# A change to a kernel

A Trainium2 kernel in Tile for eight cores. Each change is traced through the code before it is run; then its result is given, and at the end why.

## The inputs

From the reference program:

~~~python
kernel_name = 'mk_flamingo_gated_d2_seqx_r2_9564f7'
~~~

The reference program's inputs, by name, type and shape, before any split over the cores:

~~~text
x: bfloat16 [2, 1024, 512]
ctx_512: bfloat16 [2, 2048, 256]
g_xattn: bfloat16 [2]
g_ffn: bfloat16 [2]
L0_xattn_Wk: bfloat16 [512, 512]
L0_xattn_bk: bfloat16 [512]
L0_xattn_Wq: bfloat16 [512, 512]
L0_xattn_bq: bfloat16 [512]
L0_xattn_Wv: bfloat16 [512, 512]
L0_xattn_bv: bfloat16 [512]
L0_xattn_Wck: bfloat16 [256, 512]
L0_xattn_bck: bfloat16 [512]
L0_xattn_Wcq: bfloat16 [512, 512]
L0_xattn_bcq: bfloat16 [512]
L0_xattn_Wcv: bfloat16 [256, 512]
L0_xattn_bcv: bfloat16 [512]
L0_xattn_Wp: bfloat16 [512, 512]
L0_xattn_bp: bfloat16 [512]
L0_ffn_Ws: bfloat16 [512, 8]
L0_ffn_bs: bfloat16 [8]
L0_ffn_W1: bfloat16 [8, 512, 2048]
L0_ffn_b1: bfloat16 [8, 2048]
L0_ffn_W2: bfloat16 [8, 2048, 512]
L0_ffn_b2: bfloat16 [8, 512]
L1_xattn_Wq: bfloat16 [512, 512]
L1_xattn_bq: bfloat16 [512]
L1_xattn_Wk: bfloat16 [256, 512]
L1_xattn_bk: bfloat16 [512]
L1_xattn_Wv: bfloat16 [256, 512]
L1_xattn_bv: bfloat16 [512]
L1_xattn_Wo: bfloat16 [512, 512]
L1_xattn_bo: bfloat16 [512]
L1_ffn_Wr: bfloat16 [512, 8]
L1_ffn_W1: bfloat16 [8, 512, 2048]
L1_ffn_b1: bfloat16 [8, 2048]
L1_ffn_W2: bfloat16 [8, 2048, 512]
L1_ffn_b2: bfloat16 [8, 512]
~~~

## The kernel

This version passes the check below.

~~~python
import concourse.bass as bass
from concourse import mybir
from concourse.kernels.custom_comms.mesh import tile_mesh_allgather_device, tile_mesh_alltoall_device
BF = mybir.dt.bfloat16
F32 = mybir.dt.float32
I32 = mybir.dt.int32
ACTF = mybir.ActivationFunctionType
OP = mybir.AluOpType
AX = mybir.AxisListType
RG = [list(range(8))]
ALL = ("core_a", "core_b", "hbm")
HG = ("core_b", "hbm")
SCALE = 1.0 / (32.0 ** 0.5)
EPS = 1e-5
PE, ACT = mybir.EngineType.PE, mybir.EngineType.Activation
NSUB = 32
NROUND = 5
BOUND = 1e18
def input_shard_spec():
    spec = {"x": ("core_a", None, None), "ctx_512": ("core_a", None, None)}
    for n in ("Wk", "Wq", "Wv", "Wck", "Wcq", "Wcv"):
        spec["L0_xattn_" + n] = (None, HG)
    for n in ("bk", "bq", "bv", "bck", "bcq", "bcv"):
        spec["L0_xattn_" + n] = (HG,)
    for l in ("L0", "L1"):
        spec[l + "_ffn_W1"] = (ALL, None, None)
        spec[l + "_ffn_W2"] = (ALL, None, None)
        spec[l + "_ffn_b1"] = (ALL, None)
        spec[l + "_ffn_b2"] = (ALL, None)
    return spec
class K:
    pass
def kernel(tc, ins, outs):
    nc = tc.nc
    s = K()
    s.tc, s.nc, s.ins = tc, nc, ins
    order = tc.manual_schedule(engines={PE, ACT})
    with tc.sbuf_pool(name="perm", bufs=1) as perm, tc.psum_pool(name="ps", bufs=1) as ps, order:
        s.perm, s.ps, s.out = perm, ps, outs[0]
        s.res = perm.tile([128, 2, 512], F32, name="res")
        with tc.sbuf_pool(name="kv1", bufs=1) as kv1:
            s.kv1 = kv1
            s.k1T = kv1.tile([128, 4, 2048], BF, name="k1T")
            s.v1 = kv1.tile([128, 16, 512], BF, name="v1")
            s.spare = []
            with tc.sbuf_pool(name="a0", bufs=1) as a0:
                attn0(s, a0)
            with tc.sbuf_pool(name="m0", bufs=1) as m0:
                moe(s, m0, 0, 256, ACTF.Gelu_apprx_tanh)
            with tc.sbuf_pool(name="a1", bufs=1) as a1:
                attn1(s, a1)
        with tc.sbuf_pool(name="m1", bufs=1) as m1:
            moe(s, m1, 1, 512, ACTF.Gelu)
def bank(s, n):
    if n % 4 < 2:
        return psum(s, "S", [128, 2, 512], bufs=2)[:, 0, :]
    return psum(s, "YD"[n % 4 - 2], [128, 512])[:]
def idle_work(s, n):
    for _ in range(min(n, len(s.spare))):
        s.spare.pop(0)()
def keep_warm(s, n):
    if n:
        t = psum(s, "Y", [128, 512])
    for _ in range(n):
        s.nc.tensor.matmul(t[:], lhsT=s.ones[:, 0:128], rhs=s.ones[:], start=True, stop=True)
def psum(s, tag, shape, dt=F32, bufs=1):
    return s.ps.tile(shape, dt, name=tag, tag=tag, bufs=bufs)
def band(s, name, dt, fill, op, keep, dims=(128,), step=1):
    nc = s.nc
    t = s.perm.tile([128, *dims], dt, name=name)
    nc.gpsimd.memset(t[:], keep)
    pat = [[step, dims[0]]] + [[0, d] for d in dims[1:]]
    nc.gpsimd.affine_select(out=t[:], in_=t[:], compare_op=op, fill=fill, base=0, pattern=pat, channel_multiplier=-1)
    return t
URGENT = ("L0_xattn_bq", "L0_xattn_bk", "L0_xattn_bcq", "L0_xattn_bck", "L0_xattn_bv", "L0_xattn_bcv")
LATER = ("L0_xattn_bp", "L1_xattn_bo", "L1_xattn_bq", "L1_xattn_bk", "L1_xattn_bv", "L0_ffn_b1", "L1_ffn_b1")
def bias_rows(s, names, eng, nm):
    rows = s.perm.tile([56, 128], BF, name="brows" + nm)
    at = {}
    r = 0
    for n in names:
        a = s.ins[n]
        a = a[0] if "b1" in n else a[:]
        c = a.shape[0] // 128
        eng.dma_start(out=rows[r : r + c, :], in_=a.rearrange("(n p) -> n p", p=128))
        at[n] = r
        r += c
    return rows, r, at
def bias_cols(s, rows, r, at, nm):
    pb = psum(s, "m", [128, 64], BF, bufs=2)
    s.nc.tensor.transpose(pb[:, 0:r], rows[0:r, :], s.ident[0:r, 0:r])
    t = s.perm.tile([128, 56], F32, name="bT" + nm)
    s.nc.vector.tensor_copy(t[:, 0:r], pb[:, 0:r])
    for n in at:
        s.bcol[n] = (t, at[n])
def consts(s):
    nc, perm = s.nc, s.perm
    s.bcol = {}
    s.ones = perm.tile([128, 512], BF, name="ones")
    nc.vector.memset(s.ones[:], 1.0)
    s.ones_f = perm.tile([128, 128], F32, name="ones_f")
    nc.vector.memset(s.ones_f[:], 1.0)
    s.nhalf = perm.tile([128, 8], F32, name="nhalf")
    nc.vector.memset(s.nhalf[:], -0.5)
    s.dstep = perm.tile([128, NSUB - 1], F32, name="dstep")
    nc.vector.memset(s.dstep[:], -32.0)
    for lo, hi, d in ((1, 3, 2.0**-9), (3, 4, 2.0**-8), (5, 6, 2.0**-7), (9, 10, 2.0**-6), (17, 18, 2.0**-5)):
        nc.vector.memset(s.dstep[:, lo - 1 : hi - 1], -32.0 * (1.0 - d))
    s.ident = band(s, "ident", BF, 0.0, OP.is_equal, 1.0)
    s.causal = band(s, "causal", BF, 0.0, OP.is_ge, 3.0e38)
def small_loads(s):
    nc, perm, ins = s.nc, s.perm, s.ins
    s.late = bias_rows(s, LATER, nc.sync, "1")
    g = perm.tile([1, 4], BF, name="gates")
    nc.sync.dma_start(out=g[0:1, 0:2], in_=ins["g_xattn"][:].unsqueeze(0))
    nc.sync.dma_start(out=g[0:1, 2:4], in_=ins["g_ffn"][:].unsqueeze(0))
    s.g = g
    s.row = {}
    for n in ("L0_xattn_bp", "L1_xattn_bo", "L0_ffn_b2", "L1_ffn_b2", "L0_ffn_bs"):
        a = ins[n]
        d = a.shape[-1]
        t = perm.tile([1, d], BF, name="row_" + n)
        nc.sync.dma_start(out=t[:], in_=a[:] if len(a.shape) == 2 else a[:].unsqueeze(0))
        s.row[n] = t
def consts_late(s):
    nc, perm, ins = s.nc, s.perm, s.ins
    s.causalT = band(s, "causalT", BF, 3.0e38, OP.is_gt, -3.0e38)
    s.upper = band(s, "upper", BF, 0.0, OP.is_gt, 1.0)
    s.pick = band(s, "pick", BF, 0.0, OP.is_equal, 1.0, (16, 128))
    s.iota = perm.tile([128, 512], BF, name="iota")
    nc.gpsimd.iota(s.iota[:], pattern=[[1, 512]], base=-256, channel_multiplier=0, allow_small_or_imprecise_dtypes=True)
    s.kidx = perm.tile([128, 4], F32, name="kidx")
    nc.gpsimd.iota(s.kidx[:], pattern=[[128, 4]], base=-256, channel_multiplier=1, allow_small_or_imprecise_dtypes=True)
    s.cidx = perm.tile([128, NSUB - 1, 16], BF, name="cidx")
    nc.gpsimd.iota(s.cidx[:], pattern=[[1, NSUB - 1], [0, 16]], base=1, channel_multiplier=0, allow_small_or_imprecise_dtypes=True)
def gates(s):
    nc, perm = s.nc, s.perm
    gt = perm.tile([1, 4], F32, name="gt")
    nc.scalar.activation(gt[:], s.g[:], ACTF.Tanh)
    pg = psum(s, "m", [128, 4], F32, bufs=2)
    nc.tensor.matmul(pg[:], lhsT=s.ones_f[0:1, :], rhs=gt[:], start=True, stop=True)
    s.gate = perm.tile([128, 4], F32, name="gate")
    nc.vector.tensor_copy(s.gate[:], pg[:])
def bias(s, n, i=0):
    t, c = s.bcol[n]
    return t[:, c + i : c + i + 1]
def load_w(s, pool, n, kc, m, eng=None, tag=None):
    t = pool.tile([128, kc, m], BF, name="w_" + n, tag=tag or "w_" + n)
    a = s.ins[n]
    a = a[0] if len(a.shape) == 3 else a[:]
    (eng or s.nc.sync).dma_start(out=t[:], in_=a.rearrange("(c p) m -> p c m", p=128))
    return t
def ln_coef(s, pool, x, n, nm):
    nc = s.nc
    st = pool.tile([128, n, 6], F32, name="st" + nm)
    mv = pool.tile([128, n, 2], F32, name="mv" + nm)
    ve = pool.tile([128, n], F32, name="ve" + nm)
    rs = pool.tile([128, n], F32, name="rs" + nm)
    for i in range(n):
        nc.vector.bn_stats(st[:, i, :], x[:, i, :])
    for i in range(n):
        nc.vector.bn_aggr(mv[:, i, :], st[:, i, :])
    nc.vector.tensor_scalar_add(ve[:], mv[:, :, 1], EPS)
    nc.gpsimd.tensor_tensor(rs[:], ve[:], s.nhalf[:, 0:n], OP.pow)
    return mv, rs
def ln_stat(s, pool, i, nm):
    if i == 0:
        s.st = pool.tile([128, 2, 6], F32, name="st" + nm)
        s.mv = pool.tile([128, 2, 2], F32, name="mv" + nm)
        s.ve = pool.tile([128, 2], F32, name="ve" + nm)
        s.rs = pool.tile([128, 2], F32, name="rs" + nm)
    s.nc.vector.bn_stats(s.st[:, i, :], s.res[:, i, :])
    s.nc.vector.bn_aggr(s.mv[:, i, :], s.st[:, i, :])
    s.nc.vector.tensor_scalar_add(s.ve[:, i : i + 1], s.mv[:, i, 1:2], EPS)
    s.nc.gpsimd.tensor_tensor(s.rs[:, i : i + 1], s.ve[:, i : i + 1], s.nhalf[:, 0:1], OP.pow)
def router_weights(s, l, pool):
    nc = s.nc
    w, bn, ws = ((s.wp, "L0_xattn_bp", s.ws[0]), (s.wo1, "L1_xattn_bo", s.ws[1]))[l]
    wT = s.kv1.tile([128, 4, 512], BF, name=f"wT{l}", tag="wT")
    hl = s.perm.tile([128, 2, 4, 8], BF, name=f"hl{l}")
    k = s.perm.tile([128, 24], F32, name=f"rk{l}")
    s.router[l] = (hl, k)
    def turn(jp):
        t = psum(s, "m", [128, 2, 512], BF, bufs=2)
        for jj in range(2):
            for c in range(4):
                nc.tensor.transpose(t[:, jj, 128 * c : 128 * c + 128], w[:, c, 256 * jp + 128 * jj : 256 * jp + 128 * jj + 128], s.ident[:])
        (nc.scalar.copy if l else nc.vector.tensor_copy)(wT[:, 2 * jp : 2 * jp + 2, :], t[:])
    def mult():
        t = psum(s, "m", [128, 64], bufs=2)
        for c in range(4):
            for j in range(4):
                nc.tensor.matmul(t[:, 8 * c : 8 * c + 8], lhsT=wT[:, j, 128 * c : 128 * c + 128], rhs=ws[:, j, :], start=j == 0, stop=j == 3)
        bb = pool.tile([128, 4, 128], BF, name=f"bb{l}")
        bt, bc = s.bcol[bn]
        nc.vector.tensor_copy(bb[:], bt[:, bc : bc + 4].unsqueeze(2).broadcast_to([128, 4, 128]))
        for j in range(4):
            nc.tensor.matmul(t[:, 32:40], lhsT=s.ones[:, 0:128], rhs=ws[:, j, :], start=j == 0, stop=j == 3)
        for j in range(4):
            nc.tensor.matmul(t[:, 40:48], lhsT=bb[:, j, :], rhs=ws[:, j, :], start=j == 0, stop=j == 3)
        nc.tensor.matmul(t[:, 48:56], lhsT=s.ones[0:1, 0:128], rhs=s.row["L0_ffn_bs"][:], start=True, stop=True)
        nc.vector.tensor_copy(k[:], t[:, 32:56])
        hi = hl[:, 0, :, :].rearrange("p c e -> p (c e)")
        nc.vector.tensor_copy(hi, t[:, 0:32])
        nc.vector.tensor_tensor(hl[:, 1, :, :].rearrange("p c e -> p (c e)"), t[:, 0:32], hi, OP.subtract)
    return [lambda: turn(0), lambda: turn(1), mult]
def router_old(s, l, pool, parts):
    nc = s.nc
    xT = [pool.tile([128, 4, 256], BF, name=f"roT{l}{u}") for u in range(len(parts))]
    def turn(u):
        t = psum(s, "m", [128, 4, 256], BF, bufs=2)
        for i in range(2):
            for c in range(4):
                nc.tensor.transpose(t[:, c, 128 * i : 128 * i + 128], parts[u][:, i, 128 * c : 128 * c + 128], s.ident[:])
        nc.vector.tensor_copy(xT[u][:], t[:])
    def mult():
        t = psum(s, "m", [128, 2, 8], bufs=2)
        n = 4 * len(parts)
        for i in range(2):
            for q in range(n):
                nc.tensor.matmul(t[:, i, :], lhsT=xT[q // 4][:, q % 4, 128 * i : 128 * i + 128], rhs=s.ws[l][:, q % 4, :], start=q == 0, stop=q == n - 1)
        s.old = s.perm.tile([128, 2, 8], F32, name=f"old{l}")
        k = s.router[l][1]
        nc.vector.scalar_tensor_tensor(s.old[:], k[:, 8:16].unsqueeze(1).broadcast_to([128, 2, 8]), s.gate[:, l : l + 1], t[:], OP.mult, OP.add)
    return [lambda u=u: turn(u) for u in range(len(parts))] + [mult]
def router_raw(s, l, yT):
    nc = s.nc
    hl = s.router[l][0]
    t = psum(s, "m", [128, 2, 8], bufs=2)
    for i in range(2):
        for q in range(8):
            nc.tensor.matmul(t[:, i, :], lhsT=yT[:, q % 4, 128 * i : 128 * i + 128], rhs=hl[:, q // 4, q % 4, :], start=q == 0, stop=q == 7)
    s.raw = s.perm.tile([128, 2, 8], F32, name="raw")
    nc.vector.scalar_tensor_tensor(s.raw[:], t[:], s.gate[:, l : l + 1], s.old[:], OP.mult, OP.add)
def inverse(s, pool, d, nm, chk, then=None):
    nc = s.nc
    dT = pool.tile([128, 16, 32], F32, name="dT" + nm)
    nc.vector.transpose(dT[:].rearrange("p a b -> p (a b)"), d)
    r = pool.tile([128, 16], F32, name="rT" + nm)
    nc.vector.reciprocal(r[:], dT[:, :, 0])
    jk = pool.tile([128, 16], F32, name="jk" + nm)
    nc.vector.scalar_tensor_tensor(jk[:], dT[:, :, 0], 1.0, r[:], OP.mult, OP.max, accum_out=chk)
    if then is not None:
        then()
    rb = pool.tile([128, 16, 32], F32, name="rB" + nm)
    nc.vector.tensor_copy(rb[:], r[:].unsqueeze(2).broadcast_to([128, 16, 32]))
    rc = pool.tile([128, 512], F32, name="rc" + nm)
    nc.vector.transpose(rc[:], rb[:].rearrange("p a b -> p (a b)"))
    return rc
def guard_flag(s, P, chk, n):
    nc = s.nc
    jk = P.tile([128, n], F32, name="okj")
    ok = P.tile([128, 1], F32, name="ok")
    nc.vector.tensor_scalar(jk[:], chk[:], BOUND, 0.0, OP.is_le, OP.add, accum_out=ok[:])
    t = psum(s, "m", [128, 8], bufs=2)
    nc.tensor.matmul(t[0:1, 0:1], lhsT=ok[:], rhs=s.ones_f[:, 0:1], start=True, stop=True)
    flag = P.tile([1, 1], I32, name="flag")
    nc.vector.tensor_scalar(flag[:], t[0:1, 0:1], 128.0 * n - 0.5, None, OP.is_lt)
    return flag
def guard(s, flag, body):
    v = s.nc.values_load(flag[0:1, 0:1])
    with s.tc.If(v > 0, preferred_fallthrough_block=False):
        with s.tc.sbuf_pool(name="ex", bufs=1) as X:
            body(X)
def exact(s, P, srcs, outs, bcol):
    nc = s.nc
    hm = P.tile([128, 4], F32, name="xhm")
    hn = P.tile([128, 4], F32, name="xhn")
    nc.vector.memset(hm[:], 0.0)
    for h in range(4):
        nc.vector.memset(hm[32 * h : 32 * h + 32, h : h + 1], 1.0)
    nc.vector.tensor_scalar(hn[:], hm[:], -1.0, 1.0, OP.mult, OP.add)
    tbl = P.tile([128, 17], BF, name="xtbl")
    nc.vector.memset(tbl[:, 0:8], 3.0e38)
    nc.vector.memset(tbl[:, 8:17], -3.0e38)
    with s.tc.For_i(0, 32) as u:
        h, blk = u % 4, u // 4
        hs = P.tile([128, 2], F32, name="xhs")
        nc.vector.tensor_copy(hs[:, 0:1], hm[:, bass.ds(h, 1)])
        nc.vector.tensor_copy(hs[:, 1:2], hn[:, bass.ds(h, 1)])
        bt = P.tile([128, 1], F32, name="xbt")
        nc.vector.tensor_copy(bt[:], bcol(blk))
        yq = P.tile([128, 128], F32, name="xyq")
        for n, (qq, kk, vv, keys, diag) in enumerate(srcs):
            qm = P.tile([128, 128], BF, name="xqm")
            nc.vector.tensor_scalar(qm[:], qq[:, bass.ds(blk * 128, 128)], hs[:, 0:1], None, OP.mult)
            kk, vv = kk(blk), vv(blk)
            if diag:
                hl = P.tile([128, 2, 8], BF, name="xhl")
                nc.vector.tensor_copy(hl[:, 0, :], tbl[:, bass.ds(7 - blk, 8)])
                nc.vector.tensor_copy(hl[:, 1, :], tbl[:, bass.ds(8 - blk, 8)])
                mask = P.tile([128, 8, 128], BF, name="xmask")
                nc.vector.tensor_tensor(mask[:], s.causalT[:].unsqueeze(1).broadcast_to([128, 8, 128]), hl[:, 0, :].unsqueeze(2).broadcast_to([128, 8, 128]), OP.min)
                nc.vector.tensor_tensor(mask[:], mask[:], hl[:, 1, :].unsqueeze(2).broadcast_to([128, 8, 128]), OP.max)
            mx = P.tile([128, 2], F32, name="xmx")
            S = []
            for c in range(keys // 1024):
                t = psum(s, "S", [128, 2, 512], bufs=2)
                for b in range(2):
                    nc.tensor.matmul(t[:, b, :], lhsT=qm[:], rhs=kk[:, 1024 * c + 512 * b : 1024 * c + 512 * b + 512], start=True, stop=True)
                t = t[:].rearrange("p a b -> p (a b)")
                if diag:
                    nc.vector.tensor_tensor(t, t, mask[:].rearrange("p a b -> p (a b)"), OP.min)
                nc.vector.tensor_reduce(mx[:, c : c + 1], t, AX.X, OP.max)
                S.append(t)
            nm = P.tile([128, 1], F32, name="xnm")
            nc.vector.tensor_reduce(nm[:], mx[:, 0 : len(S)], AX.X, OP.max)
            nc.vector.tensor_scalar(nm[:], nm[:], -SCALE, None, OP.mult)
            p = P.tile([128, 2048], BF, name="xp")
            sm = P.tile([128, 2], F32, name="xsm")
            for c, t in enumerate(S):
                nc.scalar.activation(p[:, 1024 * c : 1024 * c + 1024], t, ACTF.Exp, scale=SCALE, bias=nm[:], accum_out=sm[:, c : c + 1])
            ri = P.tile([128, 1], F32, name="xri")
            nc.vector.tensor_reduce(ri[:], sm[:, 0 : len(S)], AX.X, OP.add)
            nc.vector.reciprocal(ri[:], ri[:])
            pT = P.tile([128, 8, 128], BF, name="xpT")
            y = psum(s, "Y", [128, 512])
            nt = keys // 128
            for k0 in range(0, nt, 8):
                t = psum(s, "m", [128, 8, 128], BF, bufs=2)
                for j in range(8):
                    nc.tensor.transpose(t[:, j, :], p[:, 128 * (k0 + j) : 128 * (k0 + j) + 128], s.ident[:])
                nc.vector.tensor_copy(pT[:], t[:])
                for j in range(8):
                    nc.tensor.matmul(y[:, 0:128], lhsT=pT[:, j, :], rhs=vv[:, k0 + j, :], start=k0 + j == 0, stop=k0 + j == nt - 1)
            if n == 0:
                nc.vector.tensor_scalar(yq[:], y[:, 0:128], ri[:], None, OP.mult)
            else:
                nc.vector.scalar_tensor_tensor(yq[:], y[:, 0:128], ri[:], yq[:], OP.mult, OP.add)
        yb = P.tile([128, 128], BF, name="xyb")
        nc.vector.tensor_copy(yb[:], yq[:])
        t = psum(s, "m", [128, 128], BF, bufs=2)
        nc.tensor.transpose(t[:], yb[:], s.ident[:])
        mine = P.tile([128, 128], F32, name="xyq")
        nc.vector.tensor_scalar(mine[:], t[:], bt[:], hs[:, 0:1], OP.add, OP.mult)
        for o, base in outs:
            old = P.tile([128, 128], F32, name="xold")
            nc.vector.tensor_scalar(old[:], o[:, bass.ds(blk * 128 + base, 128)], hs[:, 1:2], None, OP.mult)
            nc.vector.tensor_tensor(o[:, bass.ds(blk * 128 + base, 128)], old[:], mine[:], OP.add)
def attn0(s, P):
    nc, tc, ins = s.nc, s.tc, s.ins
    x = P.tile([128, 8, 512], BF, name="x")
    xr = ins["x"][0].rearrange("(n p) d -> p n d", p=128)
    ctx = P.tile([128, 16, 256], BF, name="ctx", tag="ctx")
    cr = ins["ctx_512"][0].rearrange("(n p) d -> p n d", p=128)
    def lx(h):
        nc.sync.dma_start(out=x[:, 2 * h : 2 * h + 2, :], in_=xr[:, 2 * h : 2 * h + 2, :])
    def lc(h):
        nc.sync.dma_start(out=ctx[:, 8 * h : 8 * h + 8, :], in_=cr[:, 8 * h : 8 * h + 8, :])
    lx(0)
    lx(1)
    lc(0)
    wck = load_w(s, P, "L0_xattn_Wck", 2, 128)
    wcv = load_w(s, P, "L0_xattn_Wcv", 2, 128)
    wcq = load_w(s, P, "L0_xattn_Wcq", 4, 128)
    lc(1)
    urgent = bias_rows(s, URGENT, nc.scalar, "0")
    consts(s)
    warm = P.tile([128, 8], F32, name="warm")
    nc.scalar.activation(warm[:], s.nhalf[:], ACTF.Exp)
    keep_warm(s, 16)
    wk = load_w(s, P, "L0_xattn_Wk", 4, 128)
    wq = load_w(s, P, "L0_xattn_Wq", 4, 128)
    wv = load_w(s, P, "L0_xattn_Wv", 4, 128)
    lx(2)
    lx(3)
    s.wk1 = load_w(s, s.kv1, "L1_xattn_Wk", 2, 512)
    s.wv1 = load_w(s, s.kv1, "L1_xattn_Wv", 2, 512)
    s.wp = load_w(s, s.perm, "L0_xattn_Wp", 4, 512)
    s.wq1 = load_w(s, s.perm, "L1_xattn_Wq", 4, 512)
    s.wo1 = load_w(s, s.perm, "L1_xattn_Wo", 4, 512)
    s.ws = [load_w(s, s.perm, "L0_ffn_Ws", 4, 8), load_w(s, s.perm, "L1_ffn_Wr", 4, 8)]
    small_loads(s)
    load_ffn(s, 0)
    xnT = P.tile([128, 4, 1024], BF, name="xnT")
    qT = P.tile([128, 1024], BF, name="qT")
    kT = P.tile([128, 1024], BF, name="kT")
    cqT = P.tile([128, 1024], BF, name="cqT")
    v = P.tile([128, 8, 128], BF, name="v")
    ctxT = s.ctxT = s.kv1.tile([128, 2, 2048], BF, name="ctxT")
    kcT = P.tile([128, 2048], BF, name="kcT")
    vc = P.tile([128, 16, 128], BF, name="vc")
    xns = {}
    def norm(h):
        xn = xns[h] = P.tile([128, 4, 512], BF, name="xn", tag="xn")
        for u in range(2):
            n0 = 4 * h + 2 * u
            mv, rs = ln_coef(s, P, x[:, n0 : n0 + 2, :], 2, f"a{h}{u}")
            for i in range(2):
                nc.vector.tensor_scalar(xn[:, 2 * u + i, :], x[:, n0 + i, :], mv[:, i, 0:1], rs[:, i : i + 1], OP.subtract, OP.mult)
    def xT(h, cp):
        t = psum(s, "m", [128, 2, 512], BF, bufs=2)
        for i in range(4):
            for cc in range(2):
                c = 2 * cp + cc
                nc.tensor.transpose(t[:, cc, 128 * i : 128 * i + 128], xns[h][:, i, 128 * c : 128 * c + 128], s.ident[:])
        if cp and h == 0:
            nc.vector.tensor_copy(xnT[:, 2, 0:512], t[:, 0, :])
            nc.scalar.copy(xnT[:, 3, 0:512], t[:, 1, :])
        else:
            nc.vector.tensor_copy(xnT[:, 2 * cp : 2 * cp + 2, 512 * h : 512 * h + 512], t[:])
    def halves(mult, done):
        t = []
        def first():
            t.append(psum(s, "m", [128, 512], bufs=2))
            mult(t[0], 0)
        def second():
            mult(t[0], 1)
            done(t[0])
        return [first, second]
    def proj(h, w, b, dst, eng="v"):
        def mult(t, u):
            for c in (2 * u, 2 * u + 1):
                nc.tensor.matmul(t[:], lhsT=w[:, c, :], rhs=xnT[:, c, 512 * h : 512 * h + 512], start=c == 0, stop=c == 3)
        def done(t):
            nc.vector.tensor_scalar_add(dst[:, 512 * h : 512 * h + 512], t[:], bias(s, b))
        return halves(mult, done)
    def projv(h):
        def mult(t, u):
            for i in (2 * u, 2 * u + 1):
                for c in range(4):
                    nc.tensor.matmul(t[:, 128 * i : 128 * i + 128], lhsT=xnT[:, c, 512 * h + 128 * i : 512 * h + 128 * i + 128], rhs=wv[:, c, :], start=c == 0, stop=c == 3)
        def done(t):
            nc.vector.tensor_copy(v[:, 4 * h : 4 * h + 4, :].rearrange("p i d -> p (i d)"), t[:])
        return halves(mult, done)
    def cT(g):
        t = psum(s, "m", [128, 2, 512], BF, bufs=2)
        for c in range(2):
            for i in range(4):
                nc.tensor.transpose(t[:, c, 128 * i : 128 * i + 128], ctx[:, 4 * g + i, 128 * c : 128 * c + 128], s.ident[:])
        (nc.scalar.copy if g < 1 else nc.vector.tensor_copy)(ctxT[:, :, 512 * g : 512 * g + 512], t[:])
    def ck(g):
        t = psum(s, "m", [128, 512], bufs=2)
        for c in range(2):
            nc.tensor.matmul(t[:], lhsT=wck[:, c, :], rhs=ctxT[:, c, 512 * g : 512 * g + 512], start=c == 0, stop=c == 1)
        if g < 1:
            nc.scalar.activation(kcT[:, 512 * g : 512 * g + 512], t[:], ACTF.Identity, bias=bias(s, "L0_xattn_bck"))
        else:
            nc.vector.tensor_scalar_add(kcT[:, 512 * g : 512 * g + 512], t[:], bias(s, "L0_xattn_bck"))
    def cv(g):
        t = psum(s, "m", [128, 4, 128], bufs=2)
        for i in range(4):
            for c in range(2):
                nc.tensor.matmul(t[:, i, :], lhsT=ctxT[:, c, 512 * g + 128 * i : 512 * g + 128 * i + 128], rhs=wcv[:, c, :], start=c == 0, stop=c == 1)
        (nc.scalar.copy if g < 1 else nc.vector.tensor_copy)(vc[:, 4 * g : 4 * g + 4, :], t[:])
    pid = nc.vector.partition_id()
    xo = P.tile([128, 2, 512], BF, name="xo")
    s.router = {}
    Q = ("L0_xattn_bq", qT)
    KK = ("L0_xattn_bk", kT)
    CQ = ("L0_xattn_bcq", cqT)
    norm(0)
    consts_late(s)
    cT(0)
    bias_cols(s, *urgent, "0")
    ck(0)
    xT(0, 0)
    xT(0, 1)
    for f in proj(0, wcq, *CQ):
        f()
    cv(0)
    def own_tokens():
        nc.vector.tensor_copy(xo[:], x[:, bass.ds((pid % 4) * 2, 2), :])
        nc.gpsimd.tensor_copy(s.res[:], xo[:])
    fill = []
    def more(n, fs):
        fill.extend([("", f) for f in fs[:-1]] + [(n, fs[-1])])
    for g in (1, 2, 3):
        more(f"ck{g}", [lambda g=g: cT(g), lambda g=g: ck(g)])
        more(f"cv{g}", [lambda g=g: cv(g)])
        if g == 2:
            more("n1", [lambda: norm(1)])
    more("k0", proj(0, wk, *KK))
    more("q0", proj(0, wq, *Q))
    more("v0", projv(0))
    more("", [lambda: xT(1, 0), lambda: xT(1, 1)])
    more("k1", proj(1, wk, *KK))
    more("q1", proj(1, wq, *Q))
    more("v1", projv(1))
    more("cq1", proj(1, wcq, *CQ))
    more("", [lambda: (own_tokens(), bias_cols(s, *s.late, "1")), lambda: gates(s)] + router_weights(s, 0, P) + router_old(s, 0, P, [xo]))
    s.spare = kv1_pieces(s)
    for _ in range(10):
        more("", s.spare.pop(0)("m", nc.vector))
    done = {"cq0"}
    done |= {"ck0", "cv0"}
    def pop():
        if fill:
            n, f = fill.pop(0)
            f()
            done.add(n)
    def need(n):
        while n not in done:
            pop()
    bvs = P.tile([128, 1], F32, name="bvs")
    nc.vector.tensor_add(bvs[:], bias(s, "L0_xattn_bv"), bias(s, "L0_xattn_bcv"))
    ydup = P.tile([128, 8, 256], BF, name="ydup", tag="xn")
    chk = P.tile([128, 4], F32, name="chk")
    ysb = P.tile([128, 512], F32, name="ysb")
    steps = []
    for qc, kind in ((0, 1), (0, 0), (1, 0), (1, 1)):
        n = 16 if kind else 4 * qc + 4
        for kt in range(n):
            off = 0 if kind else max(0, kt * 128 - qc * 512)
            for hp in range(2):
                steps.append((qc, kind, kt, hp, off, kt == 0, kt == n - 1))
    pairs = len(steps) // 2
    acc = {}
    def last_sums():
        w = router_weights(s, 1, s.kv1)
        kv = [(lambda f=f: [g() for g in f("S", nc.scalar)]) for f in s.spare]
        s.spare = w[0:2] + kv[0:2] + w[2:3] + kv[2:]
        idle_work(s, 4)
        s.flag = guard_flag(s, P, chk, 4)
    def finish_job(qc, kind):
        y, d = acc.pop((qc, kind))
        c = 2 * qc + kind
        yc = P.tile([128, 512], F32, name="yc")
        e = nc.vector if c == 3 else nc.gpsimd
        (nc.scalar.copy if c == 3 else nc.vector.tensor_copy)(yc[:], y[:])
        rc = inverse(s, P, d[:], "0", chk[:, c : c + 1], last_sums if c == 3 else None)
        if kind != qc:
            e.tensor_tensor(ysb[:], yc[:], rc[:], OP.mult)
            e.tensor_tensor(ysb[:], ysb[:], bvs[:].broadcast_to([128, 512]), OP.add)
        else:
            e.tensor_tensor(yc[:], yc[:], rc[:], OP.mult)
            o = [ydup[:, u + 2 * qc : u + 2 * qc + 2, :].rearrange("p j t -> p (j t)") for u in (0, 4)]
            e.tensor_tensor(o[0], yc[:], ysb[:], OP.add)
            e.tensor_copy(o[1], o[0])
    with tc.sbuf_pool(name="pp", bufs=6) as PP:
        live = {}
        def score(i):
            qc, kind, kt, hp, off, first, last = steps[i]
            if kind == 0:
                need("k%d" % qc)
                need("q%d" % qc)
                kk, qq = kT, qT
            else:
                need("cq%d" % qc)
                need("ck%d" % (kt // 4))
                kk, qq = kcT, cqT
            S = psum(s, "S", [128, 2, 512], bufs=2)
            p = PP.tile([128, 2, 512], BF, name="p")
            for hh in range(2):
                r = 32 * (2 * hp + hh)
                nc.tensor.matmul(S[:, hh, off:512], lhsT=kk[r : r + 32, 128 * kt : 128 * kt + 128],
                                 rhs=qq[r : r + 32, 512 * qc + off : 512 * qc + 512], start=True, stop=True, tile_position=(r, 0))
            nc.scalar.activation(p[:, :, off:512], S[:, :, off:512], ACTF.Exp, scale=SCALE)
            if kind == 0 and 128 * kt >= 512 * qc:
                nc.vector.tensor_tensor(p[:, :, off : off + 128], p[:, :, off : off + 128],
                                        s.causal[:].unsqueeze(1).broadcast_to([128, 2, 128]), OP.min)
            live[i] = p
        def values(j):
            qc, kind, kt, _, off, first, last = steps[2 * j]
            if kind == 0:
                need("v%d" % qc)
                vv = v
            else:
                need("cv%d" % (kt // 4))
                vv = vc
            if (qc, kind) not in acc:
                acc[qc, kind] = (psum(s, "Y", [128, 512]), psum(s, "D", [128, 512]))
            y, d = acc[qc, kind]
            ph = [live[2 * j], live[2 * j + 1]]
            for h in range(4):
                r = 32 * h
                nc.tensor.matmul(y[r : r + 32, off:512], lhsT=vv[:, kt, r : r + 32], rhs=ph[h // 2][:, h % 2, off:512], start=first, stop=last, tile_position=(0, r))
            for h in range(4):
                r = 32 * h
                nc.tensor.matmul(d[r : r + 32, off:512], lhsT=s.ones[:, 0:32], rhs=ph[h // 2][:, h % 2, off:512], start=first, stop=last, tile_position=(0, r))
            if last:
                finish_job(qc, kind)
        for j in range(pairs + 1):
            if j < pairs:
                score(2 * j)
                score(2 * j + 1)
            if j:
                values(j - 1)
            pop()
            if j > 28:
                pop()
        while fill:
            pop()
    def redo(X):
        yflat = ydup[:].rearrange("p j t -> p (j t)")
        exact(s, X, [(qT, lambda b: kT, lambda b: v, 1024, True), (cqT, lambda b: kcT, lambda b: vc, 2048, False)],
              [(yflat, 0), (yflat, 1024)], lambda b: bvs[:])
    guard(s, s.flag, redo)
    recv = P.tile([128, 8, 256], BF, name="yrecv", tag="ctx")
    tile_mesh_alltoall_device(tc, recv[:], ydup[:], replica_groups=RG)
    own = P.tile([128, 4, 256], BF, name="yown")
    idle_work(s, 4)
    nc.vector.tensor_copy(own[:], recv[:, bass.ds((pid // 4) * 4, 4), :])
    proj_res(s, own, s.wp, "L0_xattn_bp", 0)
def proj_res(s, yT, w, b, l):
    nc = s.nc
    for i in range(2):
        t = psum(s, "m", [128, 512], bufs=2)
        nc.tensor.matmul(t[:], lhsT=s.ones[0:1, 0:128], rhs=s.row[b][:], start=True, stop=False)
        for c in range(4):
            nc.tensor.matmul(t[:], lhsT=yT[:, c, 128 * i : 128 * i + 128], rhs=w[:, c, :], start=False, stop=c == 3)
        nc.vector.scalar_tensor_tensor(s.res[:, i, :], t[:], s.gate[:, l : l + 1], s.res[:, i, :], OP.mult, OP.add)
        ln_stat(s, s.perm, i, f"m{l}")
    router_raw(s, l, yT)
    if l == 0:
        idle_work(s, 4)
    else:
        keep_warm(s, 12)
def load_ffn(s, l, after=None):
    s.ffn = []
    for n, kc, m in (("W1", 4, 2048), ("W2", 16, 512)):
        t = s.perm.tile([128, kc, m], BF, name=f"w_L{l}_{n}", tag="ffn" + n)
        if after is not None:
            s.nc.vector.tensor_copy(t[0:1, 0, 0:1], after)
        s.nc.sync.dma_start(out=t[:], in_=s.ins[f"L{l}_ffn_{n}"][0].rearrange("(c p) m -> p c m", p=128))
        s.ffn.append(t)
def moe(s, P, l, k, gelu):
    nc, tc = s.nc, s.tc
    res = s.res
    nk = k // 128
    mv, rs = s.mv, s.rs
    rk = s.router[l][1]
    ng = P.tile([128, 2, 8], F32, name="ng")
    nl = P.tile([128, 2, 8], F32, name="nl")
    for i in range(2):
        nc.vector.scalar_tensor_tensor(ng[:, i, :], rk[:, 0:8], mv[:, i, 0:1], s.raw[:, i, :], OP.mult, OP.subtract)
    for i in range(2):
        if l == 0:
            nc.vector.scalar_tensor_tensor(nl[:, i, :], ng[:, i, :], rs[:, i : i + 1], rk[:, 16:24], OP.mult, OP.subtract)
        else:
            nc.vector.tensor_scalar(nl[:, i, :], ng[:, i, :], rs[:, i : i + 1], None, OP.mult)
    mn = P.tile([128, 2], F32, name="mn")
    nc.vector.tensor_reduce(mn[:], nl[:], AX.X, OP.min)
    le = P.tile([128, 2, 8], F32, name="le")
    sm = P.tile([128, 2], F32, name="sm")
    for i in range(2):
        nc.scalar.activation(le[:, i, :], nl[:, i, :], ACTF.Exp, scale=-1.0, bias=mn[:, i : i + 1], accum_out=sm[:, i : i + 1])
    dummy = P.tile([128, 8], F32, name="dummy")
    nc.vector.reciprocal(sm[:], sm[:])
    pr = P.tile([128, 8, 2], F32, name="pr")
    nc.vector.tensor_tensor(pr[:].rearrange("p e i -> p i e"), le[:], sm[:].unsqueeze(2).broadcast_to([128, 2, 8]), OP.mult)
    pv = P.tile([128, 8, 2], F32, name="pv")
    tile_mesh_alltoall_device(tc, pv[:], pr[:], replica_groups=RG)
    xb = P.tile([128, 2, 512], BF, name="xb")
    nb = P.tile([128, 2], F32, name="nb")
    nc.gpsimd.tensor_tensor(nb[:], mv[:, :, 0], rs[:], OP.mult)
    nc.gpsimd.tensor_scalar(nb[:], nb[:], -1.0, None, OP.mult)
    for i in range(2):
        nc.scalar.activation(xb[:, i, :], res[:, i, :], ACTF.Identity, bias=nb[:, i : i + 1], scale=rs[:, i : i + 1])
    xall = P.tile([128, 8, 1024], BF, name="xall")
    tile_mesh_allgather_device(tc, xall[:], xb[:].rearrange("p i d -> p (i d)"), "R p f -> S p R f", replica_groups=RG)
    pv2 = pv[:].rearrange("p r i -> p (r i)")
    pbc, parts = spread(s, P, "p", pr[:].rearrange("p e i -> p (e i)"), nc.scalar.copy)
    nt = NSUB - 1
    w = P.tile([128, 16], F32, name="w0")
    ub = P.tile([128, 16], BF, name="ub0")
    nc.vector.tensor_scalar(ub[:], pv2, float(NSUB), None, OP.mult)
    nc.vector.tensor_scalar(w[:], pv2, float(NSUB), None, OP.mult)
    for rnd in range(NROUND):
        ge = P.tile([128, nt, 16], BF, name="ge", bufs=2)
        nc.vector.tensor_tensor(ge[:], ub[:].unsqueeze(1).broadcast_to([128, nt, 16]), s.cidx[:], OP.is_ge)
        cnt = psum(s, "m", [128, nt], bufs=2)
        for j in range(16):
            nc.tensor.matmul(cnt[:], lhsT=s.ones[:, 0:128], rhs=ge[:, :, j], start=j == 0, stop=j == 15)
        parts.pop(0)()
        idle_work(s, 1)
        keep_warm(s, 2 * l)
        if rnd == 3:
            nc.scalar.activation(dummy[:], le[:, 0, :], gelu)
        w32 = P.tile([128, 16], F32, name="w32", bufs=2)
        nc.vector.tensor_scalar(w32[:], w[:], float(NSUB), None, OP.mult)
        num = P.tile([128, 1], F32, name="num", bufs=2)
        jk = P.tile([128, nt], F32, name="jkc", bufs=2)
        nc.vector.scalar_tensor_tensor(jk[:], cnt[:], float(k), s.dstep[:], OP.is_ge, OP.mult, accum_out=num[:])
        if rnd < NROUND - 1:
            ub = P.tile([128, 16], BF, name="ub", bufs=2)
            nc.vector.tensor_scalar(ub[:], w32[:], num[:], None, OP.add)
        w = P.tile([128, 16], F32, name="w", bufs=2)
        nc.vector.tensor_scalar(w[:], w32[:], num[:], None, OP.add)
    sel = P.tile([128, 16], BF, name="sel")
    nc.vector.tensor_scalar(sel[:], w[:], 0.0, None, OP.is_ge)
    cum = P.tile([128, 16], F32, name="cum")
    nc.vector.tensor_tensor_scan(cum[:], s.ones_f[:, 0:16], sel[:], 0.0, OP.mult, OP.add)
    exc = P.tile([128, 16], BF, name="exc")
    nc.vector.tensor_tensor(exc[:], cum[:], sel[:], OP.subtract)
    pp = psum(s, "m", [128, 16], bufs=2)
    nc.tensor.matmul(pp[:], lhsT=s.upper[:], rhs=sel[:], start=True, stop=False)
    nc.tensor.matmul(pp[:], lhsT=s.ones[:, 0:128], rhs=exc[:], start=False, stop=True)
    far = P.tile([128, 16], F32, name="far")
    nc.vector.tensor_scalar(far[:], sel[:], -8192.0, 8192.0 - 256.0, OP.mult, OP.add)
    pos = P.tile([128, 8, 2], F32, name="pos")
    pos2 = pos[:].rearrange("p r i -> p (r i)")
    nc.vector.tensor_tensor(pos2, pp[:], far[:], OP.add)
    posw = P.tile([128, 8, 2], F32, name="posw")
    tile_mesh_alltoall_device(tc, posw[:], pos[:], replica_groups=RG)
    posw2 = posw[:].rearrange("p r i -> p (r i)")
    oh = P.tile([128, 16, k], BF, name="oh")
    for t in range(16):
        nc.vector.tensor_scalar(oh[:, t, :], s.iota[:, 0:k], pos2[:, t : t + 1], None, OP.is_equal)
    g = [bank(s, c) for c in range(4)]
    for t in range(16):
        for c in range(4):
            nc.tensor.matmul(g[c][:, 0:k], lhsT=xall[:, t // 2, 512 * (t % 2) + 128 * c : 512 * (t % 2) + 128 * c + 128],
                             rhs=oh[:, t, :], start=t == 0, stop=t == 15)
    xsT = P.tile([128, 4, k], BF, name="xsT")
    for c in range(4):
        (nc.scalar.copy if c % 2 else nc.vector.tensor_copy)(xsT[:, c, :], g[c][:, 0:k])
    w1, w2 = s.ffn
    hT = P.tile([128, 16, k], BF, name="hT")
    cw = P.tile([128, nk, 2048], BF, name="cw")
    for f in range(16):
        t = bank(s, f)[:, 0:k]
        for c in range(4):
            nc.tensor.matmul(t, lhsT=w1[:, c, 128 * f : 128 * f + 128], rhs=xsT[:, c, :], start=c == 0, stop=c == 3)
        nc.scalar.activation(hT[:, f, :], t, gelu, bias=bias(s, f"L{l}_ffn_b1", f))
        if f == 1:
            posb, parts = spread(s, P, "q", posw2, nc.vector.tensor_copy)
        if f % 2 and parts:
            parts.pop(0)()
        if f == 11:
            for kt in range(nk):
                nc.vector.scalar_tensor_tensor(cw[:, kt, :], posb[:], s.kidx[:, kt : kt + 1], pbc[:], OP.is_equal, OP.mult)
    rcv = []
    for kt in range(nk):
        t = psum(s, "D" if kt % 2 else "Y", [128, 512])
        nc.tensor.matmul(t[:], lhsT=s.ones[0:1, 0:128], rhs=s.row[f"L{l}_ffn_b2"][:], start=True, stop=False)
        for f in range(16):
            nc.tensor.matmul(t[:], lhsT=hT[:, f, 128 * kt : 128 * kt + 128], rhs=w2[:, f, :], start=False, stop=f == 15)
        eo = P.tile([128, 512], BF, name="eo", bufs=2)
        nc.scalar.copy(eo[:], t[:])
        r = P.tile([128, 8, 512], BF, name=f"rcv{kt}")
        tile_mesh_allgather_device(tc, r[:], eo[:], "R p f -> S p R f", replica_groups=RG)
        rcv.append(r)
    gate = s.gate[:, 2 + l : 3 + l]
    nc.scalar.activation(dummy[:], hT[:, 15, 0:8], ACTF.Exp)
    acc = {}
    def combine(kt, i, c0, c1):
        if kt == 0:
            acc[i, c0] = bank(s, 2 * i + c0 // 256)[:, 0 : c1 - c0]
        for e in range(8):
            nc.tensor.matmul(acc[i, c0], lhsT=cw[:, kt, 256 * e + 128 * i : 256 * e + 128 * i + 128], rhs=rcv[kt][:, e, c0:c1],
                             start=kt == 0 and e == 0, stop=kt == nk - 1 and e == 7)
    if l == 0:
        pieces = [(0, 0, 512), (1, 0, 512)]
        for i in range(2):
            combine(0, i, 0, 512)
    else:
        pieces = [(i, c, c + 256) for i in range(2) for c in (0, 256)]
    for i, c0, c1 in pieces:
        for kt in range(1 - l, nk):
            combine(kt, i, c0, c1)
        acc_i = acc[i, c0]
        if l == 0:
            nc.vector.scalar_tensor_tensor(res[:, i, :], acc_i, gate, res[:, i, :], OP.mult, OP.add)
            ln_stat(s, s.perm, i, "b")
        else:
            fin = P.tile([128, c1 - c0], BF, name=f"fin{i}{c0}")
            nc.vector.scalar_tensor_tensor(fin[:], acc_i, gate, res[:, i, c0:c1], OP.mult, OP.add)
            every = P.tile([128, 8, c1 - c0], BF, name=f"every{i}{c0}")
            tile_mesh_allgather_device(tc, every[:], fin[:], "R p f -> S p R f", replica_groups=RG)
            for b in range(2):
                o = s.out[b].rearrange("(r i p) d -> i p r d", i=2, p=128)[i]
                nc.sync.dma_start(out=o[:, :, c0:c1], in_=every[:, 4 * b : 4 * b + 4, :])
def spread(s, P, nm, col, copy):
    nc = s.nc
    cb = P.tile([128, 16], BF, name="cb" + nm)
    rT = P.tile([16, 128], BF, name="rT" + nm)
    dst = P.tile([128, 2048], BF, name="bc" + nm)
    def turn():
        copy(cb[:], col)
        t = psum(s, "m", [128, 128], BF, bufs=2)
        nc.tensor.transpose(t[0:16, :], cb[:], s.ident[:])
        copy(rT[:], t[0:16, :])
    def part(u):
        t = psum(s, "m", [128, 512], bufs=2)
        for j in range(4):
            nc.tensor.matmul(t[:, 128 * j : 128 * j + 128], lhsT=s.pick[0:16, 4 * u + j, :], rhs=rT[:], start=True, stop=True)
        copy(dst[:, 512 * u : 512 * u + 512], t[:])
    return dst, [turn] + [lambda u=u: part(u) for u in range(4)]
def kv1_pieces(s):
    nc = s.nc
    def split(tag, eng, mult, out, b):
        t = []
        def first():
            t.append(psum(s, tag, [128, 2, 512] if tag == "S" else [128, 512], bufs=2))
            t[0] = t[0][:, 0, :] if tag == "S" else t[0][:]
            mult(t[0], 0)
        def second():
            mult(t[0], 1)
            if eng is nc.scalar:
                nc.scalar.activation(out, t[0], ACTF.Identity, bias=b()) if b else nc.scalar.copy(out, t[0])
            elif b:
                nc.vector.tensor_scalar_add(out, t[0], b())
            else:
                nc.vector.tensor_copy(out, t[0])
        return [first, second]
    def key(m, g):
        def mult(t, c):
            nc.tensor.matmul(t, lhsT=s.wk1[:, c, 128 * m : 128 * m + 128], rhs=s.ctxT[:, c, 512 * g : 512 * g + 512], start=c == 0, stop=c == 1)
        return lambda tag, eng: split(tag, eng, mult, s.k1T[:, m, 512 * g : 512 * g + 512], lambda: bias(s, "L1_xattn_bk", m))
    def val(i):
        def mult(t, c):
            nc.tensor.matmul(t, lhsT=s.ctxT[:, c, 128 * i : 128 * i + 128], rhs=s.wv1[:, c, :], start=c == 0, stop=c == 1)
        return lambda tag, eng: split(tag, eng, mult, s.v1[:, i, :], None)
    return [key(m, g) for g in range(4) for m in range(4)] + [val(i) for i in range(16)]
def attn1(s, P):
    nc, tc = s.nc, s.tc
    res = s.res
    load_ffn(s, 1, s.res[0:1, 1, 0:1])
    mv, rs = s.mv, s.rs
    xb = P.tile([128, 2, 512], BF, name="xb1")
    xT = P.tile([128, 4, 256], BF, name="xT1")
    qT = P.tile([128, 4, 256], BF, name="q1T")
    hi = P.tile([128, 2, 512], BF, name="hi")
    lo = P.tile([128, 2, 512], BF, name="lo")
    yT = P.tile([128, 4, 256], BF, name="y1T")
    chk = P.tile([128, 2], F32, name="chk1")
    live = {}
    steps = [(mp, kt, rp) for mp in range(2) for kt in range(16) for rp in range(2)]
    acc = {}
    for i in range(2):
        nc.vector.tensor_scalar(xb[:, i, :], res[:, i, :], mv[:, i, 0:1], rs[:, i : i + 1], OP.subtract, OP.mult)
    with tc.sbuf_pool(name="pp1", bufs=9) as PP:
        def query(m):
            t = psum(s, "m", [128, 256], bufs=2)
            for c in range(4):
                nc.tensor.matmul(t[:], lhsT=s.wq1[:, c, 128 * m : 128 * m + 128], rhs=xT[:, c, :], start=c == 0, stop=c == 3)
            nc.vector.tensor_scalar_add(qT[:, m, :], t[:], bias(s, "L1_xattn_bq", m))
        def score(i):
            mp, kt, rp = steps[i]
            if i % 3 < 2:
                S = psum(s, "S", [128, 2, 2, 256], bufs=2)
                S = [S[:, rr] for rr in range(2)], S
            else:
                S = [psum(s, "m", [128, 2, 256], bufs=2)[:] for _ in range(2)], None
            p = PP.tile([128, 2, 2, 256], BF, name="p1")
            for mm in range(2):
                for rr in range(2):
                    r = 32 * (2 * rp + rr)
                    m = 2 * mp + mm
                    nc.tensor.matmul(S[0][rr][:, mm, :], lhsT=s.k1T[r : r + 32, m, 128 * kt : 128 * kt + 128], rhs=qT[r : r + 32, m, :],
                                     start=True, stop=True, tile_position=(r, 0))
            live[i] = p, S
        def expo(i):
            p, (parts, whole) = live[i]
            if whole is not None:
                nc.scalar.activation(p[:], whole[:], ACTF.Exp, scale=SCALE)
            else:
                for rr in range(2):
                    nc.scalar.activation(p[:, rr], parts[rr], ACTF.Exp, scale=SCALE)
        def values(j):
            mp, kt, _ = steps[2 * j]
            first, last = kt == 0, kt == 15
            if first:
                acc[mp] = psum(s, "Y", [128, 2, 256]), psum(s, "D", [128, 2, 256])
            y, d = acc[mp]
            for heads in (0,), (1, 2, 3):
                for mm in range(2):
                    m = 2 * mp + mm
                    for h in heads:
                        r = 32 * h
                        nc.tensor.matmul(y[r : r + 32, mm, :], lhsT=s.v1[:, kt, 128 * m + r : 128 * m + r + 32], rhs=live[2 * j + h // 2][0][:, h % 2, mm, :],
                                         start=first and mm == 0, stop=last, tile_position=(0, r), skip_group_check=True)
            for h in range(4):
                r = 32 * h
                nc.tensor.matmul(d[r : r + 32, :, :], lhsT=s.ones[:, 0:32], rhs=live[2 * j + h // 2][0][:, h % 2, :, :], start=first, stop=last, tile_position=(0, r))
        def last_sums():
            keep_warm(s, 8)
            s.flag = guard_flag(s, P, chk, 2)
        def finish(mp):
            y, d = acc[mp]
            yf = P.tile([128, 2, 256], F32, name="yf1", bufs=2)
            (nc.scalar.copy if mp else nc.vector.tensor_copy)(yf[:], y[:])
            rc = inverse(s, P, d[:].rearrange("p a b -> p (a b)"), "1", chk[:, mp : mp + 1], last_sums if mp else None)
            nc.vector.tensor_tensor(yf[:].rearrange("p a b -> p (a b)"), yf[:].rearrange("p a b -> p (a b)"), rc[:], OP.mult)
            for mm in range(2):
                m = 2 * mp + mm
                nc.vector.tensor_scalar_add(yT[:, m, :], yf[:, mm, :], bias(s, "L1_xattn_bv", m))
        idle_work(s, len(s.spare))
        for i in range(2):
            t = psum(s, "m", [128, 4, 128], BF, bufs=2)
            for c in range(4):
                nc.tensor.transpose(t[:, c, :], xb[:, i, 128 * c : 128 * c + 128], s.ident[:])
            (nc.scalar.copy if i else nc.vector.tensor_copy)(xT[:, :, 128 * i : 128 * i + 128], t[:])
        nc.scalar.copy(hi[:], res[:])
        nc.gpsimd.tensor_tensor(lo[:], res[:], hi[:], OP.subtract)
        query(0)
        query(1)
        score(0)
        score(1)
        expo(0)
        expo(1)
        query(2)
        query(3)
        for f in router_old(s, 1, P, [hi, lo]):
            f()
        n = len(steps) // 2
        for j in range(1, n + 2):
            if j < n:
                for i in (2 * j, 2 * j + 1):
                    score(i)
                for i in (2 * j, 2 * j + 1):
                    expo(i)
            if j >= 2:
                values(j - 2)
                if j - 2 == n // 2 - 1:
                    finish(0)
        finish(1)
        keep_warm(s, 8)
    def redo(X):
        def keys(b):
            t = X.tile([128, 2048], BF, name="xk")
            nc.vector.tensor_copy(t[:], s.k1T[:].rearrange("p m t -> p (m t)")[:, bass.ds((b // 2) * 2048, 2048)])
            return t
        def vals(b):
            t = X.tile([128, 16, 128], BF, name="xv")
            nc.vector.tensor_copy(t[:], s.v1[:, :, bass.ds((b // 2) * 128, 128)])
            return t
        bt, bc = s.bcol["L1_xattn_bv"]
        exact(s, X, [(qT[:].rearrange("p m t -> p (m t)"), keys, vals, 2048, False)], [(yT[:].rearrange("p m t -> p (m t)"), 0)],
              lambda b: bt[:, bass.ds(b // 2 + bc, 1)])
    guard(s, s.flag, redo)
    proj_res(s, yT, s.wo1, "L1_xattn_bo", 1)
~~~

## The check

Each version is built for the chip and then run in the instruction-level simulator with its race detector on. The run must end, and the outputs must be finite and agree with the reference within bounds. A version can fail by a data race, a semaphore race, a deadlock, NaN or inf, wrong values, a read of memory that it has not written, or a refusal by the build. The simulator fills memory that was never written with NaN and refuses most reads of bytes that still belong to an earlier tile. Tile gives a tile its slot at its first write; tiles of one tag take their slots in the order in which the code first writes them, while other ready work may be reordered; a deadlock over slots is found when the kernel is built.

## Change 1, to the kernel above

~~~diff
--- before.py
+++ after.py
@@ -258,6 +258,7 @@
     nc.vector.tensor_scalar(flag[:], t[0:1, 0:1], 128.0 * n - 0.5, None, OP.is_lt)
     return flag
 def guard(s, flag, body):
+    keep_warm(s, 6)
     v = s.nc.values_load(flag[0:1, 0:1])
     with s.tc.If(v > 0, preferred_fallthrough_block=False):
         with s.tc.sbuf_pool(name="ex", bufs=1) as X:
@@ -508,7 +509,8 @@
     acc = {}
     def last_sums():
         w = router_weights(s, 1, s.kv1)
-        kv = [(lambda f=f: [g() for g in f("S", nc.scalar)]) for f in s.spare]
+        s.late_kv = s.spare[19:]
+        kv = [(lambda f=f: [g() for g in f("S", nc.scalar)]) for f in s.spare[:19]]
         s.spare = w[0:2] + kv[0:2] + w[2:3] + kv[2:]
         idle_work(s, 4)
         s.flag = guard_flag(s, P, chk, 4)
@@ -590,6 +592,7 @@
     tile_mesh_alltoall_device(tc, recv[:], ydup[:], replica_groups=RG)
     own = P.tile([128, 4, 256], BF, name="yown")
     idle_work(s, 4)
+    keep_warm(s, 6)
     nc.vector.tensor_copy(own[:], recv[:, bass.ds((pid // 4) * 4, 4), :])
     proj_res(s, own, s.wp, "L0_xattn_bp", 0)
 def proj_res(s, yT, w, b, l):
@@ -604,8 +607,7 @@
     router_raw(s, l, yT)
     if l == 0:
         idle_work(s, 4)
-    else:
-        keep_warm(s, 12)
+    keep_warm(s, 12)
 def load_ffn(s, l, after=None):
     s.ffn = []
     for n, kc, m in (("W1", 4, 2048), ("W2", 16, 512)):
@@ -890,10 +892,7 @@
         score(1)
         expo(0)
         expo(1)
-        query(2)
-        query(3)
-        for f in router_old(s, 1, P, [hi, lo]):
-            f()
+        fill = [lambda: query(2), lambda: query(3)] + [lambda p=p: [f() for f in p("m", nc.vector)] for p in s.late_kv] + router_old(s, 1, P, [hi, lo])
         n = len(steps) // 2
         for j in range(1, n + 2):
             if j < n:
@@ -901,6 +900,8 @@
                     score(i)
                 for i in (2 * j, 2 * j + 1):
                     expo(i)
+            if fill and j % 2:
+                fill.pop(0)()
             if j >= 2:
                 values(j - 2)
                 if j - 2 == n // 2 - 1:
~~~

### Trace

1. The hunks in order.
   - `guard`: six matmuls through `keep_warm` (PSUM tag "Y") before `values_load`, for both attentions.
   - `last_sums` in `attn0`: `s.spare` is split; the pieces from index 19 on go to `s.late_kv`.
   - `attn0` tail: `keep_warm(s, 6)` after the second `idle_work(s, 4)`.
   - `proj_res`: `keep_warm(s, 12)` now also for l == 0.
   - `attn1`: `query(2)`, `query(3)` and the `router_old` parts move from straight-line code into `fill`, with the late pieces (tag "m", VectorE) between them.
   - `attn1` loop: one `fill.pop(0)()` on each odd j, after the expos and before `values(j - 2)`.

2. Which pieces become late? `kv1_pieces` returns 16 keys, then 16 `val(i)`. `for _ in range(10)` pops keys 0 to 9, which leaves 22: keys 10 to 15 and val 0 to 15. `s.spare[:19]` is six keys and val 0 to 12. `s.late_kv` is val 13, 14 and 15. All keys therefore stay in the early part, so `k1T` is complete before `score(0)`, provided the early part is drained.

3. Is it drained? `s.spare` holds 3 + 19 = 22 entries. The pops are 4 in `last_sums`, 4 before `own`, 4 in `proj_res` with l == 0, and 5 in the rounds of `moe` 0: 17. Five remain (val 8 to 12), and `idle_work(s, len(s.spare))` in `attn1` runs them before the scores. The router `mult` sits at index 4 and runs in the second group, before any use of `rk1`. `moe` 1 finds an empty list, and `min(n, len(s.spare))` covers that.

4. Order of `fill`: query(2), query(3), val 13, val 14, val 15, turn(0), turn(1), mult: eight entries. `steps` has 2·16·2 = 64 entries, n = 32, and j runs from 1 to 33. The pops come at j = 1, 3, 5, 7, 9, 11, 13, 15; all eight run.

5. Does a score read `qT[:, 2, :]` or `qT[:, 3, :]` before its write? mp = 1 starts at step 32, scored at j = 16. `query(3)` is traced at j = 3, so the dependency on its `tensor_scalar_add` exists. The reads of `qT` at j ≤ 15 have m = 0 or 1, written by `query(0)` and `query(1)` above the loop.

6. Does `values` read `v1[:, 13, ...]` too early? `values(j - 2)` for mp = 0 has kt = j - 2, so kt = 13 comes at j = 15, 14 at j = 16 and 15 at j = 17. The writes are traced at j = 5, 7 and 9. Within one j the pop stands before `values`, but no late piece is even close: the margin is ten, nine and eight trips. `redo` reads `v1` after the loop. The NaN suspicion dies on these numbers.

7. Are the operands of the late pieces still alive? `val` reads `s.ctxT` and `s.wv1`. Both come from `s.kv1` (`s.kv1.tile([128, 2, 2048], ...)` and `load_w(s, s.kv1, "L1_xattn_Wv", 2, 512)`), and pool a1 opens inside the `kv1` block. With tag "m", `split` makes a [128, 512] fp32 tile: 2048 bytes, one bank. `eng` is `nc.vector` and b is None, so `nc.vector.tensor_copy(out, t[0])` evacuates PSUM to bf16 SBUF, a legal direction. The lambda binds `p=p`, so each entry keeps its own piece.

8. Slots of "m" (two). A step with i % 3 == 2 takes both slots in `score`; for j = 1, i = 2 does. `expo(2)` on ACT is issued before the pop, so `query(2)` waits for an exp that waits only for earlier matmuls. For j = 7, i = 14 takes both slots, then val 14 waits for `expo(14)`; the next "m" tiles, at j = 8 (i = 17), wait for the VectorE copy of val 14. That copy waits for nothing later on PE. At j = 15 neither 30 nor 31 gives remainder 2, and mult takes one slot, read by one VectorE op. No pair of consecutive step indices contains two with remainder 2, so no third slot is asked for while both are held.

9. Could ACT itself be stuck on `p1`? At trip j the live tiles are steps 2j-4 to 2j+1, six of nine slots, and `values(j - 2)` frees two afterwards. A pop takes no slot of that pool, so no cycle arises there.

10. `router_old`: its `roT1` tiles are written in turn at j = 11 and 13 from `hi` and `lo`, made before the loop and dependent on `res`, which is not rewritten until `proj_res`. `s.old` is set at j = 15, and `router_raw` reads it after the guard. Both `s.router[1]` and `k` come from step 3's `mult`. Every producer is traced before its consumer.

11. Open accumulation: do the fill matmuls disturb Y or D? The Trainium skill's PSUM page says a first matmul clears bits over its own 2 KiB bank and the quadrants written. Val and query write "m" banks, separate from Y and D, and each of their groups starts at c == 0 over the full width. Partial sums survive.

12. `keep_warm` and "Y" (one slot). In `attn0`'s guard the previous Y is the (1,1) accumulator, read by `nc.scalar.copy` in `finish_job`, which was traced earlier; the new Y waits for that ACT copy, whose inputs are finished matmuls. In `attn1` the previous Y user is already `keep_warm(s, 8)`. `exact` allocates Y inside the If after these matmuls; its first Y tile takes the slot from a tile that only PE touched. The tile is never read, so no stale value escapes.

13. `keep_warm(s, 6)` after the alltoall and the 12 matmuls for l = 0: Y there is last held by PE warm matmuls or by `exact`, all earlier in the code. Next comes `bank(s, 2)` in `moe` 0, first written later by PE. `keep_warm(s, 0)` in its rounds allocates nothing. A clash between row tiles in one bank would need unordered PE writes; the "m" reuse after a row-tiled score has an ACT read between, and Y's earlier matmuls use K = 128 over all rows. That question closes on `tile_position=(0, r)` for Y.

14. Space: no new SBUF tile, and PSUM stays 2 + 4 + 1 + 1 = 8 banks.

15. Weighing. No fault was found. The riskiest new access is the late write of `v1[:, 13:16]`; the line `if fill and j % 2:` runs it by j = 9, well before kt = 13 at j = 15. What remains is slot handling around the If, of which `attn1` already has the same form. The forecast is that the version will pass.

Verdict before the run: it passes the check (chance of passing: 92 in 100).

### Result

The version passed the check.

## Why change 1 passed

A near version deadlocked:

~~~text
concourse.bass_interp.DeadlockException: Deadlock detected!
Tile m_2684 (needed by I-2687, InstMatmult from kernel.py::843) is waiting for a slot of tag 'm' (without tag= or offset=, a tile's tag is its name) of pool 'ps' (bufs=2); all of that tag's slots are held by m_2643, m_2683.
If the tiles on a line above must be live at the same time, raise bufs= for their tag or give some of them another tag.
Core 0, ins I-2688, InstMatmult from kernel.py::843 deadlocked waiting for instruction I-2687, InstMatmult from kernel.py::843 to start in instruction I-2688
[cut]
~~~

From that version to this one:

~~~diff
--- before.py
+++ after.py
@@ -893,5 +893,5 @@
         expo(0)
         expo(1)
-        fill = [lambda: query(2), lambda: query(3)] + [f for p in s.late_kv for f in p("m", nc.vector)] + router_old(s, 1, P, [hi, lo])
+        fill = [lambda: query(2), lambda: query(3)] + [lambda p=p: [f() for f in p("m", nc.vector)] for p in s.late_kv] + router_old(s, 1, P, [hi, lo])
         n = len(steps) // 2
         for j in range(1, n + 2):
~~~

The easiest place to break is the two-slot tag "m" in the `attn1` loop. A step with `i % 3 == 2` makes `score` take both slots for its pair of tiles. Each late piece from `split` has two halves: `first()` takes an "m" tile, and only `second()` issues the final matmul and the VectorE copy that frees it.

The line that keeps it right is `[lambda p=p: [f() for f in p("m", nc.vector)] for p in s.late_kv]`: one `fill` entry runs both halves. No score is then traced between taking the slot and the copy that empties it.

The near version made each half its own entry, and `if fill and j % 2:` pops one every second trip. Val 13's `first()` then falls at j = 5 and its `second()` at j = 7, after the scores of j = 7. There `score(14)` needs both slots.

The message fits: m_2684 waits while m_2643 and m_2683 hold both slots. The last diff's header puts `expo(0)` at line 893, and counting back from it `kernel.py::843` is the matmul of `score`. So m_2683 and m_2684 are the pair of `score(14)`, and m_2643 is val 13's tile, the only earlier "m" tile whose copy is still to come. PE is in `manual_schedule(engines={PE, ACT})`, so `second()` cannot pass the blocked score matmul, and `expo(14)` cannot free m_2683 before that score finishes. The rule, that a tile waits for a slot of its tag, comes from the message.

The trace in hindsight. The forecast was right. Step 8 decided it: the copy of a late piece "waits for nothing later on PE", so each "m" slot can free even while the next two-slot score waits for it. The near version fails exactly where that stops being true. Step 8 did not spell out that one entry runs both halves; step 7 remarks only on the `p=p` binding. One clause is false: step 8 ends with "no third slot is asked for while both are held", yet at j = 1, 5, 7, 11 and 13 the pop asks for one while a score's pair holds both, as its own val 14 case says. That does no harm, because the exps that free the pair are already issued on ACT and wait only for earlier matmuls. The other steps hold. The recount agrees: 22 entries with 17 popped and five left, eight fills at j = 1 to 15, margins of ten, nine and eight trips. The pass settles for the checker the slot handling around the If that step 15 left open; whether the chip behaves the same is not run.

To carry over. When work that takes a PSUM slot in one callback and frees it in a later one is spread through a loop on an engine with a fixed order, check that no allocation needing all of that tag's slots falls between the two callbacks.
